# A change to a kernel

A Trainium2 kernel in Tile for eight cores. Each change is traced through the code before it is run; then its result is given, and at the end why.

## The inputs

From the reference program:

~~~python
kernel_name = 'mk_xattn_ffn_d1_seqx_r2_e051df'
~~~

The reference program's inputs, by name, type and shape, before any split over the cores:

~~~text
x: bfloat16 [8, 512, 512]
ctx_1024: bfloat16 [8, 512, 512]
L0_xattn_Wq: bfloat16 [512, 512]
L0_xattn_bq: bfloat16 [512]
L0_xattn_Wk: bfloat16 [512, 512]
L0_xattn_bk: bfloat16 [512]
L0_xattn_Wv: bfloat16 [512, 512]
L0_xattn_bv: bfloat16 [512]
L0_xattn_Wo: bfloat16 [512, 512]
L0_xattn_bo: bfloat16 [512]
L0_ffn_U1: bfloat16 [512, 128]
L0_ffn_V1: bfloat16 [128, 2048]
L0_ffn_b1: bfloat16 [2048]
L0_ffn_U2: bfloat16 [2048, 128]
L0_ffn_V2: bfloat16 [128, 512]
L0_ffn_b2: bfloat16 [512]
~~~

## The kernel

This version passes the check below.

~~~python
import math
import concourse.bass as bass
import concourse.tile as tile
from concourse import mybir
from concourse.libnrt import PhysicalAddress, logical_to_physical_core_id
from concourse.masks import make_identity
from concourse.replica_groups import get_dma_mask_from_physical
BF = mybir.dt.bfloat16
F32 = mybir.dt.float32
ALU = mybir.AluOpType
ACTF = mybir.ActivationFunctionType
POOL = mybir.EngineType.Pool
SP = mybir.EngineType.SP
ENGINES = {
    mybir.EngineType.PE, mybir.EngineType.Activation, mybir.EngineType.DVE, mybir.EngineType.Pool, mybir.EngineType.SP,
}
EPS = 1e-5
MOST = 1e30
def input_shard_spec():
    return {
        "x": (("core_a", "core_b", "hbm"), None, None),
        "ctx_1024": (("core_a", "core_b", "hbm"), None, None),
    }
def _phys(arm, rank):
    return logical_to_physical_core_id(arm.logical - arm.logical % 8 + rank, arm.node_id_4)
def kernel(tc, ins, outs):
    nc = tc.nc
    x, ctx = ins["x"], ins["ctx_1024"]
    Wq, bq = ins["L0_xattn_Wq"], ins["L0_xattn_bq"]
    Wk, bk = ins["L0_xattn_Wk"], ins["L0_xattn_bk"]
    Wv, bv = ins["L0_xattn_Wv"], ins["L0_xattn_bv"]
    Wo, bo = ins["L0_xattn_Wo"], ins["L0_xattn_bo"]
    U1, V1, b1 = ins["L0_ffn_U1"], ins["L0_ffn_V1"], ins["L0_ffn_b1"]
    U2, V2, b2 = ins["L0_ffn_U2"], ins["L0_ffn_V2"], ins["L0_ffn_b2"]
    out = outs[0]
    scale = 1.0 / math.sqrt(32.0)
    with (
        tc.sbuf_pool(name="const", bufs=1) as cp,
        tc.sbuf_pool(name="work", bufs=3) as wp,
        tc.psum_pool(name="ps", bufs=3) as psm,
    ):
        ctxT = cp.tile([128, 4, 512], BF, name="ctxT")
        wkT = cp.tile([128, 4, 512], BF, name="wkT")
        wqT = cp.tile([128, 4, 512], BF, name="wqT")
        wvT = cp.tile([128, 4, 512], BF, name="wvT")
        woT = cp.tile([128, 4, 512], BF, name="woT")
        xs = cp.tile([128, 4, 512], BF, name="xs")
        brow = cp.tile([8, 128], BF, name="brow")
        b1row = cp.tile([16, 128], BF, name="b1row")
        b1p = cp.tile([128, 128], BF, name="b1p")
        ind = cp.tile([128, 4, 4, 128], BF, name="ind")
        bvb = cp.tile([128, 512], BF, name="bvb")
        bob = cp.tile([128, 512], BF, name="bob")
        b2b = cp.tile([128, 512], BF, name="b2b")
        u1 = cp.tile([128, 4, 128], BF, name="u1")
        v1 = cp.tile([128, 2048], BF, name="v1")
        u2 = cp.tile([128, 16, 128], BF, name="u2")
        v2 = cp.tile([128, 512], BF, name="v2")
        ident = cp.tile([128, 128], BF, name="ident")
        mhalf = cp.tile([128, 4], F32, name="mhalf")
        zero = cp.tile([128, 512], BF, name="zero")
        junk = cp.tile([128, 8], F32, name="junk")
        vext = cp.tile([128, 4, 16, 33], BF, name="vext")
        bcol = cp.tile([128, 24], F32, name="bcol")
        xn = cp.tile([128, 4, 512], BF, name="xn")
        xnT = cp.tile([128, 4, 512], BF, name="xnT")
        mv = cp.tile([128, 4, 2], F32, name="mv")
        rstd = cp.tile([128, 4], F32, name="rstd")
        st = cp.tile([128, 4, 6], F32, name="st")
        KT = cp.tile([128, 4, 512], BF, name="KT")
        PA = cp.tile([128, 4, 3 * 512], BF, name="PA")
        PB = cp.tile([128, 4, 7 * 512], BF, name="PB")
        QT = cp.tile([128, 4, 512], BF, name="QT")
        xb = cp.tile([128, 4, 512], F32, name="xb")
        attnT = cp.tile([128, 4, 512], BF, name="attnT")
        res = cp.tile([128, 4, 512], BF, name="res")
        rl = cp.tile([128, 2, 4, 8, 1], F32, name="rl")
        x1 = cp.tile([128, 4, 512], BF, name="x1")
        u1c = cp.tile([128, 4, 128], BF, name="u1c")
        u1m = cp.tile([128, 128], BF, name="u1m")
        mean = cp.tile([128, 128], BF, name="mean")
        x1b = cp.tile([128, 4, 512], F32, name="x1b")
        xn2 = cp.tile([128, 4, 512], BF, name="xn2")
        xn2T = cp.tile([128, 4, 4, 128], BF, name="xn2T")
        mv2 = cp.tile([128, 4, 2], F32, name="mv2")
        st2 = cp.tile([128, 4, 6], F32, name="st2")
        rs2 = cp.tile([128, 4], F32, name="rs2")
        P1 = cp.tile([128, 512], BF, name="P1")
        HT = cp.tile([128, 16, 512], BF, name="HT")
        Q2 = cp.tile([128, 512], BF, name="Q2")
        okm = cp.tile([128, 64], F32, name="okm")
        okb = cp.tile([128, 1], BF, name="okb")
        ones = cp.tile([128, 1], BF, name="ones")
        flag = cp.tile([1, 16], F32, name="flag")
        flags = cp.tile([1, 8, 16], F32, name="flags")
        fsum = cp.tile([1, 1], F32, name="fsum")
        fint = cp.tile([1, 1], mybir.dt.int32, name="fint")
        recv = [cp.tile([128, 7, 512], BF, name=f"recv{i}") for i in range(4)]
        def bcast(v):
            return v.rearrange("(o d) -> o d", o=1).broadcast_to([128, 512])
        def transposed(dst, src, lo, hi, eng=nc.sync):
            eng.dma_start_transpose(out=dst[:, :, lo:hi], in_=src[lo:hi, :])
        sched = tc.manual_schedule(engines=ENGINES)
        sched.__enter__()
        nc.vector.memset(b1p[:], 0.0)
        xr = x[0].rearrange("(a p) d -> p a d", p=128)
        nc.sync.dma_start(out=xs[:, 0:2], in_=xr[:, 0:2])
        nc.vector.memset(junk[:], 0.0)
        nc.vector.memset(zero[:], 0.0)
        nc.scalar.activation(out=junk[:], in_=junk[:], func=ACTF.Exp, scale=1.0)
        transposed(ctxT, ctx[0], 0, 256)
        make_identity(nc, ident[:])
        nc.gpsimd.memset(mhalf[:], -0.5)
        nc.gpsimd.memset(mean[:], 1.0 / 512.0)
        nc.gpsimd.memset(ones[:], 1.0)
        nc.gpsimd.memset(vext[:, :, :, 32:33], 1.0)
        transposed(wkT, Wk, 0, 256)
        transposed(wqT, Wq, 0, 256)
        nc.scalar.activation(out=junk[0:8, :], in_=xs[0:8, 0, 0:8], func=ACTF.Identity, scale=1.0)
        nc.scalar.dma_start(out=brow[0:4, :], in_=bq.rearrange("(a b) -> a b", b=128))
        nc.scalar.dma_start(out=brow[4:8, :], in_=bk.rearrange("(a b) -> a b", b=128))
        nc.scalar.dma_start(out=xs[:, 2:4], in_=xr[:, 2:4])
        transposed(wkT, Wk, 256, 512)
        transposed(wqT, Wq, 256, 512)
        transposed(ctxT, ctx[0], 256, 512)
        transposed(wvT, Wv, 0, 512)
        nc.sync.dma_start(out=bvb[:], in_=bcast(bv))
        transposed(woT, Wo, 0, 512)
        nc.sync.dma_start(out=b1row[:], in_=b1.rearrange("(a b) -> a b", b=128))
        nc.sync.dma_start(out=b1p[0:16, :], in_=b1.rearrange("(a b) -> a b", b=128))
        nc.sync.dma_start(out=bob[:], in_=bcast(bo))
        nc.sync.dma_start(out=u1[:], in_=U1.rearrange("(a p) r -> p a r", p=128))
        nc.sync.dma_start(out=v1[:], in_=V1[:, :])
        nc.sync.dma_start(out=u2[:], in_=U2.rearrange("(a p) r -> p a r", p=128))
        nc.sync.dma_start(out=v2[:], in_=V2[:, :])
        nc.sync.dma_start(out=b2b[:], in_=bcast(b2))
        nc.gpsimd.memset(ind[:], 0.0)
        for _ in range(11):
            w = psm.tile([128, 512], F32, name="warm", tag="m")
            nc.tensor.matmul(w[:], lhsT=zero[:, 0:128], rhs=zero[:], start=True, stop=True)
        def bn1(a):
            nc.vector.bn_stats(out=st[:, a, :], in_=xs[:, a, :])
        def ln1(h):
            bn1(2 * h)
            bn1(2 * h + 1)
            var1(h)
            pow1(h)
        def var1(h):
            a2 = slice(2 * h, 2 * h + 2)
            for a in (2 * h, 2 * h + 1):
                nc.vector.bn_aggr(out=mv[:, a, :], in_=st[:, a, :])
            nc.vector.tensor_scalar(out=rstd[:, a2], in0=mv[:, a2, 1], scalar1=EPS, scalar2=None, op0=ALU.add)
        def pow1(h):
            a2 = slice(2 * h, 2 * h + 2)
            nc.gpsimd.tensor_tensor(out=rstd[:, a2], in0=rstd[:, a2], in1=mhalf[:, 0:2], op=ALU.pow)
        def ln1_apply(a):
            nc.vector.tensor_scalar(
                out=xn[:, a, :], in0=xs[:, a, :], scalar1=mv[:, a, 0:1], scalar2=rstd[:, a : a + 1],
                op0=ALU.subtract, op1=ALU.mult,
            )
        def x_transpose(a):
            xT_e(a, xT_m(a))
        def xT_m(a):
            pt = psm.tile([128, 4, 128], BF, name="ptx", tag="m")
            for d in range(4):
                nc.tensor.transpose(pt[:, d, :], xn[:, a, d * 128 : (d + 1) * 128], ident[:])
            return pt
        def xT_e(a, pt, copy=nc.vector.tensor_copy):
            copy(out=xnT[:, :, a * 128 : (a + 1) * 128], in_=pt[:])
        def proj(g, h, wT, src, dst, bofs, eng):
            if eng == "first":
                p = pool["ob"].tile([128, 512], F32, name="pp", tag="ob")[:, 0:256]
            else:
                p = psm.tile([128, 256], F32, name="pp", tag="m")
            cols = slice(h * 256, h * 256 + 256)
            for d in range(4):
                nc.tensor.matmul(
                    p[:], lhsT=wT[:, d, g * 128 : (g + 1) * 128], rhs=src[:, d, cols], start=(d == 0), stop=(d == 3)
                )
            if eng in ("first", "later"):
                return p
            evac(p, g, h, dst, bofs, eng)
        def evac(p, g, h, dst, bofs, eng):
            cols = slice(h * 256, h * 256 + 256)
            bias = bcol[:, bofs + g : bofs + g + 1]
            if eng == "act":
                nc.scalar.activation(out=dst[:, g, cols], in_=p[:], func=ACTF.Identity, bias=bias, scale=1.0)
            else:
                nc.vector.tensor_scalar(out=dst[:, g, cols], in0=p[:], scalar1=bias, scalar2=None, op0=ALU.add)
        def bias_cols(rows, lo, n):
            bias_e(bias_m(rows, n), lo, n)
        def bias_m(rows, n):
            pt = psm.tile([128, n], BF, name="ptb", tag="m")
            nc.tensor.transpose(pt[:], rows[:], ident[0:n, 0:n])
            return pt
        def bias_e(pt, lo, n):
            nc.vector.tensor_copy(out=bcol[:, lo : lo + n], in_=pt[:])
        def K(g, h, eng="dve"):
            return proj(g, h, wkT, ctxT, KT, 4, eng)
        def Q(g, h, eng="dve"):
            return proj(g, h, wqT, xnT, QT, 0, eng)
        def V(kb):
            VE(kb, VM(kb))
        def VM(kb):
            p = psm.tile([128, 16, 32], F32, name="pv", tag="m")
            for d in range(4):
                nc.tensor.matmul(
                    p[:], lhsT=ctxT[:, d, kb * 128 : (kb + 1) * 128], rhs=wvT[:, d, :], start=(d == 0), stop=(d == 3)
                )
            return p
        def VE(kb, p):
            nc.vector.tensor_tensor(
                out=vext[:, kb, :, 0:32], in0=p[:], in1=bvb[:].rearrange("p (h e) -> p h e", e=32), op=ALU.add
            )
        po = [None] * 4
        pool = {"m": psm}
        def O(i, ds):
            q = slice(i * 128, (i + 1) * 128)
            if ds[0] == 0:
                po[i] = pool["o3" if i == 3 else "m"].tile(
                    [128, 512], F32, name="po", tag="ob" if i == 3 else "m"
                )
            for d in ds:
                nc.tensor.matmul(po[i][:], lhsT=attnT[:, d, q], rhs=woT[:, d, :], start=(d == 0), stop=(d == 3))
        def res1(i):
            nc.vector.tensor_tensor(out=x1[:, i, :], in0=po[i][:], in1=xb[:, i, :], op=ALU.add)
        def bn2(i):
            nc.vector.bn_stats(out=st2[:, i, :], in_=x1[:, i, :])
        def rstd2(i):
            var2(i)
            pow2(i)
        def var2(i):
            nc.vector.bn_aggr(out=mv2[:, i, :], in_=st2[:, i, :])
            r = rs2[:, i : i + 1]
            nc.vector.tensor_scalar(out=r, in0=mv2[:, i, 1:2], scalar1=EPS, scalar2=None, op0=ALU.add)
        def pow2(i):
            r = rs2[:, i : i + 1]
            nc.gpsimd.tensor_tensor(out=r, in0=r, in1=mhalf[:, 0:1], op=ALU.pow)
        def center_m():
            p = psm.tile([128, 128], F32, name="pm", tag="m")
            for d in range(4):
                nc.tensor.matmul(p[:], lhsT=mean[:], rhs=u1[:, d, :], start=(d == 0), stop=(d == 3))
            return p
        def center_e(p):
            nc.vector.tensor_copy(out=u1m[:], in_=p[:])
        def center_p():
            nc.gpsimd.tensor_tensor(
                out=u1c[:], in0=u1[:], in1=u1m[:].rearrange("p (o r) -> p o r", o=1).broadcast_to([128, 4, 128]),
                op=ALU.subtract,
            )
        def ln2(i):
            bn2(i)
            rstd2(i)
        def add_b2(i, eng=nc.gpsimd):
            eng.tensor_tensor(out=x1b[:, i, :], in0=x1[:, i, :], in1=b2b[:], op=ALU.add)
        def add_bo(a):
            nc.gpsimd.tensor_tensor(out=xb[:, a, :], in0=xs[:, a, :], in1=bob[:], op=ALU.add)
        def up_t(i):
            up_te(i, up_tm(i))
        def up_tm(i):
            tp = psm.tile([128, 4, 128], BF, name="tpx", tag="m")
            for d in range(4):
                nc.tensor.transpose(tp[:, d, :], x1[:, i, d * 128 : (d + 1) * 128], ident[:])
            return tp
        def up_te(i, tp, copy=nc.vector.tensor_copy):
            copy(out=xn2T[:, i], in_=tp[:])
        def up_td(i):
            nc.sync.dma_start_transpose(out=xn2T[:, i], in_=x1[:, i, :])
        def up(i):
            pu = up_a(i)
            up_pe(i, up_pm(pu, up_s(i, pu)))
        def up_a(i):
            pu = psm.tile([128, 2, 128], F32, name="pu", tag="m")
            for d in range(4):
                nc.tensor.matmul(pu[:, 0], lhsT=xn2T[:, i, d, :], rhs=u1c[:, d, :], start=(d == 0), stop=(d == 3))
            return pu
        def up_s(i, pu):
            a = wp.tile([128, 128], BF, name="ua")
            nc.vector.tensor_scalar(out=a[:], in0=pu[:, 0], scalar1=rs2[:, i : i + 1], scalar2=None, op0=ALU.mult)
            return a
        def up_pm(pu, a):
            nc.tensor.matmul(pu[:, 1], lhsT=a[:], rhs=ident[:], start=True, stop=True)
            return pu
        def up_pe(i, pu, copy=nc.vector.tensor_copy):
            copy(out=P1[:, i * 128 : (i + 1) * 128], in_=pu[:, 1])
        def hidden(i, cs, mode="f"):
            for f4 in cs:
                gelu(i, f4, hid_m(i, f4, mode), mode)
        def hid_m(i, f4, mode):
            c = slice(i * 128, (i + 1) * 128)
            ph = pool["h"].tile([128, 4, 128], F32, name="ph", tag="h")
            if mode == "f":
                nc.tensor.matmul(ph[:], lhsT=b1p[:], rhs=ind[:, f4], start=True, stop=False)
            for f in range(4):
                ft = f4 * 4 + f
                nc.tensor.matmul(
                    ph[:, f, :], lhsT=v1[:, ft * 128 : (ft + 1) * 128], rhs=P1[:, c],
                    start=mode != "f", stop=(f == 3 or mode != "f"),
                )
            return ph
        def hid_d(i, f4, ph):
            hs = wp.tile([128, 4, 128], F32, name="hs")
            b = bcol[:, 8 + 4 * f4 : 12 + 4 * f4].rearrange("p (f o) -> p f o", o=1).broadcast_to([128, 4, 128])
            nc.vector.tensor_tensor(out=hs[:], in0=ph[:], in1=b, op=ALU.add)
            return hs
        def gelu(i, f4, h, mode):
            c = slice(i * 128, (i + 1) * 128)
            if mode != "b":
                nc.scalar.activation(
                    out=HT[:, f4 * 4 : f4 * 4 + 4, c], in_=h[:], func=ACTF.Gelu_apprx_tanh, scale=1.0
                )
                return
            for f in range(4):
                ft = f4 * 4 + f
                nc.scalar.activation(
                    out=HT[:, ft, c], in_=h[:, f, :], func=ACTF.Gelu_apprx_tanh,
                    bias=bcol[:, 8 + ft : 9 + ft], scale=1.0,
                )
        def down(i):
            pq = None
            for f4 in range(4):
                pq = down_m(i, f4, pq)
            down_e(i, pq)
        def down_m(i, f4, pq):
            c = slice(i * 128, (i + 1) * 128)
            if f4 == 0:
                pq = psm.tile([128, 128], F32, name="pq", tag="m")
            for ft in range(4 * f4, 4 * f4 + 4):
                nc.tensor.matmul(pq[:], lhsT=u2[:, ft, :], rhs=HT[:, ft, c], start=(ft == 0), stop=(ft == 15))
            return pq
        def down_e(i, pq, copy=nc.vector.tensor_copy):
            copy(out=Q2[:, i * 128 : (i + 1) * 128], in_=pq[:])
        def fin(i):
            fin_add(i, fin_mm(i))
        def fin_mm(i):
            py = psm.tile([128, 512], F32, name="py", tag="m")
            nc.tensor.matmul(py[:], lhsT=Q2[:, i * 128 : (i + 1) * 128], rhs=v2[:], start=True, stop=True)
            return py
        def fin_add(i, py):
            nc.vector.tensor_tensor(out=res[:, i, :], in0=py[:], in1=x1b[:, i, :], op=ALU.add)
        def health_a():
            r = rl[:].rearrange("p a g c e -> p (a g c e)")
            nc.vector.tensor_scalar(out=okm[:], in0=r, scalar1=1.0 / MOST, scalar2=None, op0=ALU.is_ge)
            nc.vector.scalar_tensor_tensor(
                out=okm[:], in0=r, scalar=MOST, in1=okm[:], op0=ALU.is_le, op1=ALU.mult
            )
            with nc.allow_low_precision("counts up to 64 are exact in bf16"):
                nc.vector.reduce_sum(out=okb[:], in_=okm[:], axis=mybir.AxisListType.X)
        def health_m():
            p = psm.tile([1, 1], F32, name="pk", tag="m")
            nc.tensor.matmul(p[:], lhsT=okb[:], rhs=ones[:], start=True, stop=True)
            return p
        def health_e(p):
            nc.vector.tensor_scalar(
                out=flag[:], in0=p[:].broadcast_to([1, 16]), scalar1=-1.0, scalar2=8192.0, op0=ALU.mult, op1=ALU.add
            )
        rounds = {
            0: [[(0, 0), (0, 1), (1, 1)], [(1, 0), (2, 0)], [(2, 1), (3, 1), (3, 0)]],
            1: [
                [(0, 2), (0, 0)], [(0, 3), (1, 3), (0, 1)], [(1, 2), (1, 0)], [(2, 2), (1, 1)],
                [(2, 3), (3, 3), (2, 0)], [(3, 2), (2, 1)], [(3, 0), (3, 1)],
            ],
        }
        place = {}
        for h, rs in rounds.items():
            for n, segs in enumerate(rs):
                o = n * 512
                for g, kb in segs:
                    q0 = max(kb * 128, h * 256)
                    place[h, g, kb] = (o, q0)
                    o += (h + 1) * 256 - q0
                assert o == (n + 1) * 512
        groups = [list(range(8))]
        def gather(cc, sems, pieces=range(4)):
            for arm in tc.SwitchCoreId([POOL, SP], n=256):
                me = arm.logical % 8
                root = PhysicalAddress.from_phys(_phys(arm, 0), arm.node_id_4)
                if me == 0:
                    inc = sum(
                        bin(get_dma_mask_from_physical(_phys(arm, r), arm.pa.phys)).count("1") for r in range(1, 8)
                    )
                    def own(i):
                        rows = slice(i * 128, (i + 1) * 128)
                        nc.sync.dma_start(out=out[0, rows, :], in_=res[:, i, :])
                    def theirs(i):
                        rows = slice(i * 128, (i + 1) * 128)
                        if len(sems) == 4:
                            cc.wait_inc(sems[i], inc, acquire=[recv[i][:]])
                        nc.sync.dma_start(out=out[1:8, rows, :].rearrange("r p d -> p r d"), in_=recv[i][:])
                    if pieces[0] == 0:
                        cc.wait_entry_barrier(synchronizes=[r[:] for r in recv])
                        own(0)
                    if len(sems) == 1:
                        cc.wait_inc(sems[0], 4 * inc, acquire=[r[:] for r in recv])
                    for i in pieces:
                        if i > 0:
                            own(i)
                            theirs(i - 1)
                    if pieces[-1] == 3:
                        theirs(3)
                else:
                    for i in pieces:
                        cc.remote_dma(
                            recv[i][:, me - 1, :], res[:, i, :], remote_sem=sems[i % len(sems)],
                            pid=root.pnc, routing_id=root.rid,
                            dma_engine_mask=get_dma_mask_from_physical(arm.pa.phys, root.phys),
                        )
        with (
            tc.psum_pool(name="po", bufs=1) as pso,
        ):
            pool["ob"] = pool["o3"] = pso
            sc = {}
            A, B = (0, 1), (2, 3)
            def SM(h, n, js):
                hi = 256 * (h + 1)
                for half in (A, B):
                    if half[0] in js:
                        t = pool["s"].tile([128, 2, 512], F32, name=f"s{half[0]}", tag=f"s{half[0]}")
                        sc.update({half[0]: t[:, 0], half[1]: t[:, 1], half: t[:]})
                for g, kb in rounds[h][n]:
                    o, q0 = place[h, g, kb]
                    o -= n * 512
                    for j in js:
                        nc.tensor.matmul(
                            sc[j][:, o : o + hi - q0],
                            lhsT=KT[32 * j : 32 * j + 32, g, kb * 128 : (kb + 1) * 128],
                            rhs=QT[32 * j : 32 * j + 32, g, q0:hi],
                            start=True, stop=True,
                        )
            def EX(h, n, js):
                P = PB if h else PA
                nc.scalar.activation(
                    out=P[:, js[0] : js[0] + 2, n * 512 : n * 512 + 512], in_=sc[js], func=ACTF.Exp, scale=scale
                )
            def diags(h, n):
                return [place[h, g, kb][0] for g, kb in rounds[h][n] if place[h, g, kb][1] == kb * 128]
            def sel(h, diag):
                P = PB if h else PA
                while diag:
                    lo = diag.pop(0)
                    w = 1
                    while diag and diag[0] == lo + w * 128:
                        diag.pop(0)
                        w += 1
                    d = P[:, :, lo : lo + w * 128].rearrange("p j (w q) -> p j w q", q=128)
                    nc.gpsimd.affine_select(
                        out=d, in_=d, pattern=[[0, 4], [0, w], [1, 128]], base=0, channel_multiplier=-1,
                        compare_op=ALU.is_ge, fill=0.0,
                    )
            def AV(g, h):
                return AVe(g, h, AVm(g, h))
            def AVm(g, h, js=(0, 1, 2, 3), ob=None):
                if ob is None:
                    ob = pso.tile([128, 512], F32, name="ob", tag="ob")
                P = PB if h else PA
                for b in range(2):
                    q = h * 256 + b * 128
                    at = []
                    for kb in range(2 * h + b + 1):
                        o, q0 = place[h, g, kb]
                        at.append((kb, o + q - q0))
                    for j in js:
                        c = (b * 4 + j) * 33
                        for n, (kb, o) in enumerate(at):
                            nc.tensor.matmul(
                                ob[:, c : c + 33], lhsT=P[:, j, o : o + 128], rhs=vext[:, kb, 4 * g + j, :],
                                start=(n == 0), stop=(n == len(at) - 1),
                            )
                return ob
            def AVe(g, h, ob):
                a = wp.tile([128, 8, 32], BF, name="at")
                o3 = ob[:, 0:264].rearrange("p (h e) -> p h e", e=33)
                r = rl[:, h, g]
                nc.vector.reciprocal(out=r, in_=o3[:, :, 32:33])
                nc.vector.tensor_tensor(out=a[:], in0=o3[:, :, 0:32], in1=r.broadcast_to([128, 8, 32]), op=ALU.mult)
                return a
            def Td(g, h, a):
                nc.sync.dma_start_transpose(
                    out=attnT[:, g, h * 256 : h * 256 + 256].rearrange("p (b q) -> p b q", b=2),
                    in_=a[:].rearrange("p h e -> p (h e)"),
                )
            def Tm(g, h, a):
                if g == 3:
                    tp = pool["o3"].tile([128, 2, 128], BF, name="tpa", tag="ob")
                else:
                    tp = psm.tile([128, 2, 128], BF, name="tpa", tag="m")
                af = a[:].rearrange("p (b h) e -> p b (h e)", b=2)
                for b in range(2):
                    nc.tensor.transpose(tp[:, b, :], af[:, b, :], ident[:])
                return tp
            def Te(g, h, tp, copy):
                copy(
                    out=attnT[:, g, h * 256 : h * 256 + 256].rearrange("p (b q) -> p b q", b=2), in_=tp[:]
                )
            with tc.psum_pool(name="pscore", bufs=1) as pss:
                pool["s"] = pss
                ln1(0)
                nc.gpsimd.affine_select(
                    out=ind[:], in_=ind[:], pattern=[[-4, 4], [-1, 4], [0, 128]], base=0, channel_multiplier=1,
                    compare_op=ALU.not_equal, fill=1.0,
                )
                ln1_apply(0)
                ln1_apply(1)
                k00 = K(0, 0, "first")
                l0 = xT_m(0)
                l1 = xT_m(1)
                xT_e(0, l0, nc.vector.tensor_copy)
                bqt = bias_m(brow, 8)
                bias_e(bqt, 0, 8)
                xT_e(1, l1, nc.scalar.copy)
                k10 = K(1, 0, "later")
                evac(k00, 0, 0, KT, 4, "dve")
                q10 = Q(1, 0, "later")
                q00 = Q(0, 0, "later")
                evac(k10, 1, 0, KT, 4, "dve")
                evac(q10, 1, 0, QT, 0, "act")
                evac(q00, 0, 0, QT, 0, "act")
                bn1(2)
                k20 = K(2, 0, "later")
                SM(0, 0, A + B)
                bn1(3)
                var1(1)
                evac(k20, 2, 0, KT, 4, "act")
                pow1(1)
                EX(0, 0, A)
                q20 = Q(2, 0, "later")
                evac(q20, 2, 0, QT, 0, "dve")
                q30 = Q(3, 0, "later")
                k11 = K(1, 1, "later")
                ln1_apply(3)
                EX(0, 0, B)
                evac(q30, 3, 0, QT, 0, "act")
                k01 = K(0, 1, "later")
                evac(k11, 1, 1, KT, 4, "act")
                evac(k01, 0, 1, KT, 4, "dve")
                SM(0, 1, A + B)
                ln1_apply(2)
                k30 = K(3, 0, "later")
                v0m = VM(0)
                l2 = xT_m(2)
                evac(k30, 3, 0, KT, 4, "dve")
                sel(0, diags(0, 0))
                l3 = xT_m(3)
                EX(0, 1, A)
                EX(0, 1, B)
                VE(0, v0m)
                SM(0, 2, A + B)
                sel(0, diags(0, 1))
                xT_e(3, l3, nc.vector.tensor_copy)
                xT_e(2, l2, nc.vector.tensor_copy)
                v1m = VM(1)
                VE(1, v1m)
                q01 = Q(0, 1, "later")
                EX(0, 2, A)
                q11 = Q(1, 1, "later")
                o00 = AVm(0, 0, A)
                EX(0, 2, B)
                AVm(0, 0, B, o00)
                evac(q01, 0, 1, QT, 0, "dve")
                SM(1, 0, A + B)
                evac(q11, 1, 1, QT, 0, "act")
                EX(1, 0, A)
                a00 = AVe(0, 0, o00)
                q31 = Q(3, 1, "later")
                o10 = AVm(1, 0, A)
                AVm(1, 0, B, o10)
                a10 = AVe(1, 0, o10)
                v3m = VM(3)
                sel(0, diags(0, 2))
                o20 = AVm(2, 0, A)
                EX(1, 0, B)
                SM(1, 1, A + B)
                add_bo(1)
                evac(q31, 3, 1, QT, 0, "dve")
                EX(1, 1, A)
                AVm(2, 0, B, o20)
                Td(1, 0, a10)
                sel(1, diags(1, 0))
                v2m = VM(2)
                q21 = Q(2, 1, "later")
                a20 = AVe(2, 0, o20)
                EX(1, 1, B)
                VE(3, v3m)
                o30 = AVm(3, 0, A)
                Td(0, 0, a00)
                VE(2, v2m)
                add_bo(0)
                AVm(3, 0, B, o30)
                SM(1, 2, A + B)
                a30 = AVe(3, 0, o30)
                k21 = K(2, 1, "later")
                evac(q21, 2, 1, QT, 0, "act")
                sel(1, diags(1, 1))
                add_bo(2)
                k31 = K(3, 1, "later")
                add_bo(3)
                EX(1, 2, B)
                o01 = AVm(0, 1, A)
                mt = center_m()
                EX(1, 2, A)
                Td(2, 0, a20)
                evac(k21, 2, 1, KT, 4, "dve")
                AVm(0, 1, B, o01)
                SM(1, 3, A + B)
                sel(1, diags(1, 2))
                evac(k31, 3, 1, KT, 4, "act")
                O(0, [0])
                Td(3, 0, a30)
                O(0, [1])
                O(0, [2])
                a01 = AVe(0, 1, o01)
                EX(1, 3, A)
                O(0, [3])
                EX(1, 3, B)
                O(1, [0])
                SM(1, 4, A)
                O(1, [1])
                SM(1, 4, B)
                center_e(mt)
                O(1, [2])
                O(1, [3])
                EX(1, 4, A)
                Td(0, 1, a01)
                res1(0)
                up_td(0)
                SM(1, 5, A)
                o11 = AVm(1, 1, A)
                center_p()
                bn2(0)
                AVm(1, 1, B, o11)
                var2(0)
                EX(1, 4, B)
                res1(1)
                sel(1, diags(1, 3))
                sel(1, diags(1, 4))
                up_td(1)
                SM(1, 5, B)
                pow2(0)
                EX(1, 5, A)
                pu0 = up_a(0)
                bn2(1)
                a11 = AVe(1, 1, o11)
                SM(1, 6, A)
                var2(1)
                w0 = up_s(0, pu0)
                o21 = AVm(2, 1, A)
                EX(1, 5, B)
                EX(1, 6, A)
                add_b2(0, nc.vector)
                SM(1, 6, B)
                Td(1, 1, a11)
                up_pm(pu0, w0)
                AVm(2, 1, B, o21)
                up_pe(0, pu0, nc.vector.tensor_copy)
                a21 = AVe(2, 1, o21)
                bt = bias_m(b1row, 16)
                bias_e(bt, 8, 16)
                pu1 = up_a(1)
                EX(1, 6, B)
            with tc.psum_pool(name="ph", bufs=4, reuse_waits="tile") as phh:
                pool["h"] = phh
                h00 = hid_m(0, 0, "d")
                sel(1, diags(1, 5))
                pow2(1)
                O(2, [0])
                o31 = AVm(3, 1, A)
                w1 = up_s(1, pu1)
                AVm(3, 1, B, o31)
                h00 = hid_d(0, 0, h00)
                h01 = hid_m(0, 1, "b")
                up_pm(pu1, w1)
                gelu(0, 0, h00, "d")
                a31 = AVe(3, 1, o31)
                t21 = Tm(2, 1, a21)
                up_pe(1, pu1, nc.vector.tensor_copy)
                h03 = hid_m(0, 3, "b")
                Te(2, 1, t21, nc.vector.tensor_copy)
                h02 = hid_m(0, 2, "d")
                with tc.collective(
                    replica_groups=groups, shared_outs=[flags[:]] + [r[:] for r in recv], sems=5
                ) as cc:
                    t31 = Tm(3, 1, a31)
                    Te(3, 1, t31, nc.vector.tensor_copy)
                    gelu(0, 1, h01, "b")
                    O(2, [1])
                    gelu(0, 3, h03, "b")
                    h02 = hid_d(0, 2, h02)
                    O(2, [2])
                    O(2, [3])
                    add_b2(1)
                    h11 = hid_m(1, 1, "b")
                    O(3, [0])
                    res1(2)
                    h12 = hid_m(1, 2, "b")
                    O(3, [1])
                    xt2 = up_tm(2)
                    bn2(2)
                    O(3, [2])
                    O(3, [3])
                    up_te(2, xt2, nc.vector.tensor_copy)
                    d0 = down_m(0, 0, None)
                    var2(2)
                    gelu(0, 2, h02, "d")
                    pu2 = up_a(2)
                    res1(3)
                    d0 = down_m(0, 1, d0)
                    d0 = down_m(0, 2, d0)
                    add_b2(2)
                    pow2(2)
                    d0 = down_m(0, 3, d0)
                    gelu(1, 2, h12, "b")
                    w2 = up_s(2, pu2)
                    h10 = hid_m(1, 0, "b")
                    bn2(3)
                    up_pm(pu2, w2)
                    gelu(1, 1, h11, "b")
                    up_pe(2, pu2, nc.vector.tensor_copy)
                    down_e(0, d0, nc.scalar.copy)
                    var2(3)
                    h13 = hid_m(1, 3, "b")
                    xt3 = up_tm(3)
                    y0 = fin_mm(0)
                    h20 = hid_m(2, 0, "d")
                    up_te(3, xt3, nc.vector.tensor_copy)
                    h21 = hid_m(2, 1, "b")
                    gelu(1, 0, h10, "b")
                    pu3 = up_a(3)
                    fin_add(0, y0)
                    pow2(3)
                    d1 = down_m(1, 0, None)
                    w3 = up_s(3, pu3)
                    d1 = down_m(1, 1, d1)
                    gelu(1, 3, h13, "b")
                    d1 = down_m(1, 2, d1)
                    d1 = down_m(1, 3, d1)
                    h20 = hid_d(2, 0, h20)
                    h22 = hid_m(2, 2, "f")
                    up_pm(pu3, w3)
                    down_e(1, d1, nc.vector.tensor_copy)
                    y1 = fin_mm(1)
                    gelu(2, 1, h21, "b")
                    gather(cc, cc.sems[0:4], [0])
                    up_pe(3, pu3, nc.vector.tensor_copy)
                    h23 = hid_m(2, 3, "b")
                    gelu(2, 0, h20, "d")
                    h31 = hid_m(3, 1, "d")
                    d2 = down_m(2, 0, None)
                    fin_add(1, y1)
                    d2 = down_m(2, 1, d2)
                    h30 = hid_m(3, 0, "d")
                    h31 = hid_d(3, 1, h31)
                    gelu(2, 2, h22, "f")
                    gelu(2, 3, h23, "b")
                    d2 = down_m(2, 2, d2)
                    gelu(3, 1, h31, "d")
                    h30 = hid_d(3, 0, h30)
                    d2 = down_m(2, 3, d2)
                    health_a()
                    h32 = hid_m(3, 2, "f")
                    down_e(2, d2, nc.scalar.copy)
                    add_b2(3)
                    y2 = fin_mm(2)
                    gather(cc, cc.sems[0:4], [1])
                    gelu(3, 0, h30, "d")
                    h33 = hid_m(3, 3, "f")
                    d3 = down_m(3, 0, None)
                    d3 = down_m(3, 1, d3)
                    fin_add(2, y2)
                    gelu(3, 2, h32, "f")
                    gelu(3, 3, h33, "f")
                    d3 = down_m(3, 2, d3)
                    d3 = down_m(3, 3, d3)
                    down_e(3, d3, nc.vector.tensor_copy)
                    pk = health_m()
                    y3 = fin_mm(3)
                    fin_add(3, y3)
                    health_e(pk)
                    gather(cc, cc.sems[0:4], [2, 3])
                    cc.remote_dma_broadcast_einops(flags[:], flag[:], remote_sem=cc.sems[4], repeat="R p f -> S p R f")
                    cc.wait_inc(cc.sems[4], 16, acquire=[flags[:]])
        nc.vector.reduce_sum(out=fsum[:], in_=flags[:, :, 0], axis=mybir.AxisListType.X)
        nc.vector.tensor_scalar(out=fint[:], in0=fsum[:], scalar1=0.5, scalar2=None, op0=ALU.is_ge)
        bad = nc.values_load(fint[0:1, 0:1], min_val=0, max_val=1)
        with tc.If(bad != 0, preferred_fallthrough_block=False):
            with (
                tc.psum_pool(name="fs", bufs=1) as fs,
                tc.psum_pool(name="fo", bufs=1) as fo,
            ):
                for b in range(4):
                    nk = (b + 1) * 128
                    qs = slice(b * 128, nk)
                    row = wp.tile([128, 16, 32], BF, name="row")
                    for g in range(4):
                        sc = fs.tile([128, 4, 512], F32, name="sc", tag="s")
                        for j in range(4):
                            nc.tensor.matmul(
                                sc[:, j, 0:nk], lhsT=QT[32 * j : 32 * j + 32, g, qs],
                                rhs=KT[32 * j : 32 * j + 32, g, 0:nk], start=True, stop=True,
                            )
                        sm = x1b
                        nc.vector.tensor_copy(out=sm[:, :, 0:nk], in_=sc[:, :, 0:nk])
                        nc.gpsimd.affine_select(
                            out=sm[:, :, qs], in_=sm[:, :, qs], pattern=[[0, 4], [-1, 128]], base=0,
                            channel_multiplier=1, compare_op=ALU.is_ge, fill=-3e38,
                        )
                        mx = wp.tile([128, 4], F32, name="mx")
                        nc.vector.reduce_max(out=mx[:], in_=sm[:, :, 0:nk], axis=mybir.AxisListType.X)
                        nc.vector.tensor_tensor(
                            out=sm[:, :, 0:nk], in0=sm[:, :, 0:nk],
                            in1=mx[:].rearrange("p (h o) -> p h o", o=1).broadcast_to([128, 4, nk]),
                            op=ALU.subtract,
                        )
                        pr = xn2
                        nc.scalar.activation(out=pr[:, :, 0:nk], in_=sm[:, :, 0:nk], func=ACTF.Exp, scale=scale)
                        ob = fo.tile([128, 4, 33], F32, name="fob", tag="o")
                        for j in range(4):
                            tp = psm.tile([128, 4, 128], BF, name="ftp", tag="m")
                            for kb in range(b + 1):
                                nc.tensor.transpose(tp[:, kb, :], pr[:, j, kb * 128 : (kb + 1) * 128], ident[:])
                            pT = wp.tile([128, 4, 128], BF, name="pT")
                            nc.vector.tensor_copy(out=pT[:, 0 : b + 1], in_=tp[:, 0 : b + 1])
                            for kb in range(b + 1):
                                nc.tensor.matmul(
                                    ob[:, j, :], lhsT=pT[:, kb, :], rhs=vext[:, kb, 4 * g + j, :],
                                    start=(kb == 0), stop=(kb == b),
                                )
                        r = wp.tile([128, 4, 1], F32, name="fr")
                        nc.vector.reciprocal(out=r[:], in_=ob[:, :, 32:33])
                        nc.vector.tensor_tensor(
                            out=row[:, 4 * g : 4 * g + 4, :], in0=ob[:, :, 0:32], in1=r[:].broadcast_to([128, 4, 32]),
                            op=ALU.mult,
                        )
                    tp = psm.tile([128, 4, 128], BF, name="ftr", tag="m")
                    rf = row[:].rearrange("p (g h) e -> p g (h e)", g=4)
                    for g in range(4):
                        nc.tensor.transpose(tp[:, g, :], rf[:, g, :], ident[:])
                    nc.vector.tensor_copy(out=attnT[:, :, qs], in_=tp[:])
            with (
                tc.psum_pool(name="fh", bufs=4) as fh,
                tc.psum_pool(name="fq", bufs=1) as fq,
            ):
                pool["h"], pool["o3"] = fh, fq
                for i in range(4):
                    O(i, range(4))
                    res1(i)
                    ln2(i)
                    add_b2(i)
                    up_t(i)
                    up(i)
                    hidden(i, range(4))
                    down(i)
                    fin(i)
            with tc.collective(replica_groups=groups, shared_outs=[r[:] for r in recv], sems=1) as cc:
                gather(cc, cc.sems)
        sched.__exit__(None, None, None)
~~~

## The check

Each version is built for the chip and then run in the instruction-level simulator with its race detector on. The run must end, and the outputs must be finite and agree with the reference within bounds. A version can fail by a data race, a semaphore race, a deadlock, NaN or inf, wrong values, a read of memory that it has not written, or a refusal by the build. The simulator fills memory that was never written with NaN and refuses most reads of bytes that still belong to an earlier tile. Tile gives a tile its slot at its first write; tiles of one tag take their slots in the order in which the code first writes them, while other ready work may be reordered; a deadlock over slots is found when the kernel is built.

## Change 1, to the kernel above

~~~diff
--- before.py
+++ after.py
@@ -95,7 +95,7 @@
         flags = cp.tile([1, 8, 16], F32, name="flags")
         fsum = cp.tile([1, 1], F32, name="fsum")
         fint = cp.tile([1, 1], mybir.dt.int32, name="fint")
-        recv = [cp.tile([128, 7, 512], BF, name=f"recv{i}") for i in range(4)]
+        recv = [cp.tile([128, 7, 512 if i < 3 else 256], BF, name=f"recv{i}") for i in range(5)]
         def bcast(v):
             return v.rearrange("(o d) -> o d", o=1).broadcast_to([128, 512])
         def transposed(dst, src, lo, hi, eng=nc.sync):
@@ -131,9 +131,10 @@
         nc.sync.dma_start(out=bob[:], in_=bcast(bo))
         nc.sync.dma_start(out=u1[:], in_=U1.rearrange("(a p) r -> p a r", p=128))
         nc.sync.dma_start(out=v1[:], in_=V1[:, :])
-        nc.sync.dma_start(out=u2[:], in_=U2.rearrange("(a p) r -> p a r", p=128))
-        nc.sync.dma_start(out=v2[:], in_=V2[:, :])
-        nc.sync.dma_start(out=b2b[:], in_=bcast(b2))
+        def last_loads():
+            nc.sync.dma_start(out=u2[:], in_=U2.rearrange("(a p) r -> p a r", p=128))
+            nc.sync.dma_start(out=v2[:], in_=V2[:, :])
+            nc.sync.dma_start(out=b2b[:], in_=bcast(b2))
         nc.gpsimd.memset(ind[:], 0.0)
         for _ in range(11):
             w = psm.tile([128, 512], F32, name="warm", tag="m")
@@ -332,12 +333,12 @@
             copy(out=Q2[:, i * 128 : (i + 1) * 128], in_=pq[:])
         def fin(i):
             fin_add(i, fin_mm(i))
-        def fin_mm(i):
+        def fin_mm(i, c=slice(0, 512)):
             py = psm.tile([128, 512], F32, name="py", tag="m")
-            nc.tensor.matmul(py[:], lhsT=Q2[:, i * 128 : (i + 1) * 128], rhs=v2[:], start=True, stop=True)
+            nc.tensor.matmul(py[:, c], lhsT=Q2[:, i * 128 : (i + 1) * 128], rhs=v2[:, c], start=True, stop=True)
             return py
-        def fin_add(i, py):
-            nc.vector.tensor_tensor(out=res[:, i, :], in0=py[:], in1=x1b[:, i, :], op=ALU.add)
+        def fin_add(i, py, c=slice(0, 512)):
+            nc.vector.tensor_tensor(out=res[:, i, c], in0=py[:, c], in1=x1b[:, i, c], op=ALU.add)
         def health_a():
             r = rl[:].rearrange("p a g c e -> p (a g c e)")
             nc.vector.tensor_scalar(out=okm[:], in0=r, scalar1=1.0 / MOST, scalar2=None, op0=ALU.is_ge)
@@ -371,7 +372,10 @@
                     o += (h + 1) * 256 - q0
                 assert o == (n + 1) * 512
         groups = [list(range(8))]
-        def gather(cc, sems, pieces=range(4)):
+        def piece(i):
+            b, c = min(i, 3), slice(0, 512) if i < 3 else slice((i - 3) * 256, (i - 2) * 256)
+            return b, slice(b * 128, (b + 1) * 128), c
+        def gather(cc, sems, pieces=range(5)):
             for arm in tc.SwitchCoreId([POOL, SP], n=256):
                 me = arm.logical % 8
                 root = PhysicalAddress.from_phys(_phys(arm, 0), arm.node_id_4)
@@ -380,28 +384,29 @@
                         bin(get_dma_mask_from_physical(_phys(arm, r), arm.pa.phys)).count("1") for r in range(1, 8)
                     )
                     def own(i):
-                        rows = slice(i * 128, (i + 1) * 128)
-                        nc.sync.dma_start(out=out[0, rows, :], in_=res[:, i, :])
+                        b, rows, c = piece(i)
+                        nc.sync.dma_start(out=out[0, rows, c], in_=res[:, b, c])
                     def theirs(i):
-                        rows = slice(i * 128, (i + 1) * 128)
-                        if len(sems) == 4:
+                        b, rows, c = piece(i)
+                        if len(sems) == 5:
                             cc.wait_inc(sems[i], inc, acquire=[recv[i][:]])
-                        nc.sync.dma_start(out=out[1:8, rows, :].rearrange("r p d -> p r d"), in_=recv[i][:])
+                        nc.sync.dma_start(out=out[1:8, rows, c].rearrange("r p d -> p r d"), in_=recv[i][:])
                     if pieces[0] == 0:
                         cc.wait_entry_barrier(synchronizes=[r[:] for r in recv])
                         own(0)
                     if len(sems) == 1:
-                        cc.wait_inc(sems[0], 4 * inc, acquire=[r[:] for r in recv])
+                        cc.wait_inc(sems[0], 5 * inc, acquire=[r[:] for r in recv])
                     for i in pieces:
                         if i > 0:
                             own(i)
                             theirs(i - 1)
-                    if pieces[-1] == 3:
-                        theirs(3)
+                    if pieces[-1] == 4:
+                        theirs(4)
                 else:
                     for i in pieces:
+                        b, rows, c = piece(i)
                         cc.remote_dma(
-                            recv[i][:, me - 1, :], res[:, i, :], remote_sem=sems[i % len(sems)],
+                            recv[i][:, me - 1, :], res[:, b, c], remote_sem=sems[i % len(sems)],
                             pid=root.pnc, routing_id=root.rid,
                             dma_engine_mask=get_dma_mask_from_physical(arm.pa.phys, root.phys),
                         )
@@ -606,6 +611,7 @@
                 evac(k31, 3, 1, KT, 4, "act")
                 O(0, [0])
                 Td(3, 0, a30)
+                last_loads()
                 O(0, [1])
                 O(0, [2])
                 a01 = AVe(0, 1, o01)
@@ -677,7 +683,7 @@
                 Te(2, 1, t21, nc.vector.tensor_copy)
                 h02 = hid_m(0, 2, "d")
                 with tc.collective(
-                    replica_groups=groups, shared_outs=[flags[:]] + [r[:] for r in recv], sems=5
+                    replica_groups=groups, shared_outs=[flags[:]] + [r[:] for r in recv], sems=6
                 ) as cc:
                     t31 = Tm(3, 1, a31)
                     Te(3, 1, t31, nc.vector.tensor_copy)
@@ -739,7 +745,7 @@
                     down_e(1, d1, nc.vector.tensor_copy)
                     y1 = fin_mm(1)
                     gelu(2, 1, h21, "b")
-                    gather(cc, cc.sems[0:4], [0])
+                    gather(cc, cc.sems[0:5], [0])
                     up_pe(3, pu3, nc.vector.tensor_copy)
                     h23 = hid_m(2, 3, "b")
                     gelu(2, 0, h20, "d")
@@ -760,7 +766,7 @@
                     down_e(2, d2, nc.scalar.copy)
                     add_b2(3)
                     y2 = fin_mm(2)
-                    gather(cc, cc.sems[0:4], [1])
+                    gather(cc, cc.sems[0:5], [1])
                     gelu(3, 0, h30, "d")
                     h33 = hid_m(3, 3, "f")
                     d3 = down_m(3, 0, None)
@@ -772,12 +778,14 @@
                     d3 = down_m(3, 3, d3)
                     down_e(3, d3, nc.vector.tensor_copy)
                     pk = health_m()
-                    y3 = fin_mm(3)
-                    fin_add(3, y3)
                     health_e(pk)
-                    gather(cc, cc.sems[0:4], [2, 3])
-                    cc.remote_dma_broadcast_einops(flags[:], flag[:], remote_sem=cc.sems[4], repeat="R p f -> S p R f")
-                    cc.wait_inc(cc.sems[4], 16, acquire=[flags[:]])
+                    y3a = fin_mm(3, slice(0, 256))
+                    fin_add(3, y3a, slice(0, 256))
+                    y3b = fin_mm(3, slice(256, 512))
+                    fin_add(3, y3b, slice(256, 512))
+                    gather(cc, cc.sems[0:5], [2, 3, 4])
+                    cc.remote_dma_broadcast_einops(flags[:], flag[:], remote_sem=cc.sems[5], repeat="R p f -> S p R f")
+                    cc.wait_inc(cc.sems[5], 16, acquire=[flags[:]])
         nc.vector.reduce_sum(out=fsum[:], in_=flags[:, :, 0], axis=mybir.AxisListType.X)
         nc.vector.tensor_scalar(out=fint[:], in0=fsum[:], scalar1=0.5, scalar2=None, op0=ALU.is_ge)
         bad = nc.values_load(fint[0:1, 0:1], min_val=0, max_val=1)
~~~

### Trace

1. The hunks in order.
- `recv`: five tiles; 0 to 2 are [128, 7, 512], 3 and 4 are [128, 7, 256], BF.
- The three loads of `u2`, `v2`, `b2b` are wrapped in `last_loads()`.
- `fin_mm` and `fin_add` take a column slice `c`, default all 512.
- `piece(i)` is new; `gather` defaults to `range(5)`.
- `own`, `theirs`, the wait total (5 × `inc`), the last-piece test (4) and the `remote_dma` operands use `piece`.
- `last_loads()` is called after `Td(3, 0, a30)`.
- The collective has `sems=6`; three `gather` calls pass `cc.sems[0:5]`.
- The tail does `health_e` first, then two half-width pairs of matmul and add, then pieces [2, 3, 4]; flags move to `cc.sems[5]`.

2. Space of `recv`. Before: 4 × 7 × 512 × 2 = 28672 bytes per partition. After: 3 × 7168 + 2 × 3584 = 21504 + 7168 = 28672. There is no growth, so no total is needed. The names `recv0` to `recv4` are distinct, so in a `bufs=1` pool no two of them compete for one slot.

3. Does anything read `u2`, `v2` or `b2b` before the moved loads are written in the code? Reads of `b2b` are in `add_b2`; its first call is `add_b2(0, nc.vector)`, after the `SM(1, 6, A)` line, well after `last_loads()`. Reads of `u2` are in `down_m`, first `d0 = down_m(0, 0, None)` inside the collective. Reads of `v2` are in `fin_mm`, first `y0 = fin_mm(0)`. `center_m` reads `u1`, whose load stayed in place. So each reader follows its writer in trace order, and Tile adds the wait on the DMA's completion. The fallback reads come later still.

4. Can the moved loads block the SP queue in a cycle? Their neighbours are `Td(3, 0, a30)` before and `Td(0, 1, a01)` after. `Td(3, 0)` waits for `a30`, which DVE writes from `o30`; `o30` needs `vext`, `PA` and matmuls whose inputs were loaded at the start. The loads themselves have destinations nobody touched earlier, so they carry no data wait. Nothing upstream of `a30` needs `u2`, `v2` or `b2b`. The queue advances.

5. Do the loads disturb the transposes around them? They are plain copies on the same SP queue. The Trainium skill, on the DMA page, states that two transposing streams must be kept apart, but that a transpose next to ordinary DMAs needs nothing. All transposing DMAs remain on SP, so no second stream has appeared.

6. `piece` by hand. i=0: b=0, rows 0:128, c 0:512. i=2: b=2, rows 256:384, c 0:512. i=3: b=3, rows 384:512, c 0:256. i=4: `min(4, 3)` = 3, rows 384:512, c 256:512. The five pieces cover the 512 × 512 output once each, with no overlap.

7. Shapes in the copies. `own(3)`: `out[0, 384:512, 0:256]` against `res[:, 3, 0:256]`, both [128, 256]. `theirs(4)`: `out[1:8, 384:512, 256:512]` rearranged to [128, 7, 256], against `recv[4][:]`, [128, 7, 256]. `remote_dma` for i=4 at `me`=7: `recv[4][:, 6, :]` is [128, 256], and its source `res[:, 3, 256:512]` is [128, 256]. Index 6 is the last of 7. Destination partitions remain dim 0. All agree.

8. The main gathers. Call [0]: entry barrier, `own(0)`; the loop skips i=0; `pieces[-1]` is 0. Call [1]: `own(1)`, `theirs(0)`. Call [2, 3, 4]: `own(2)`, `theirs(1)`, `own(3)`, `theirs(2)`, `own(4)`, `theirs(3)`, then `theirs(4)`. Each `theirs` is issued once and each own piece once.

9. Semaphores in the main collective. `sems[i % 5]` with i from 0 to 4 gives each piece its own semaphore. Each receives one `remote_dma` from each of seven ranks; `inc` sums the mask bits of those seven routes, and depends on the mask, not on the byte count. Rows still number 128, and the mask does not depend on the narrower columns. `len(sems) == 5` is true for the slice `cc.sems[0:5]`, so the wait is kept. The flags use index 5, the last of 6, outside that slice; the wait for 16 there shares nothing with pieces.

10. Fallback gather. `cc.sems` has length 1, so `theirs` does not wait, and `wait_inc(sems[0], 5 * inc, ...)` runs once before the loop. Seven senders each send five pieces, all to `sems[0]`, totalling 5 × `inc`. That equals the wait, and no smaller total can be taken for completion of all. The fallback collective's `shared_outs` lists every `recv`, including `recv[4]`, so the peers' reuse of those bytes after the main output copies is ordered the way it is for the others.

11. PSUM slots of tag "m" in the tail, three slots. First writes in order: d2, y2, d3, pk, y3a, y3b. With d2, y2, d3 holding the three, pk takes d2's slot after `down_e(2, ...)`; y3a takes y2's after `fin_add(2, y2)`; y3b takes d3's after `down_e(3, ...)`. All three releasing reads precede the takers in the code, and none depends on y3a or y3b. Does one more tile tip this into a deadlock? PE order is d3, pk, y3a, y3b; DVE order is `fin_add(2)`, `down_e(3)`, `health_e`, add a, add b. Every wait points backward.

12. The half tiles. `fin_mm(3, slice(0, 256))` writes `py[:, 0:256]` with `start=True`, and `fin_add` reads exactly 0:256. The second tile has 256:512 written and read alone. The unwritten halves are never read. Both sit in separate banks, so the matmul of y3b may overlap the DVE read of y3a without the bank collision that the Trainium skill's PSUM page warns of. Output `res[:, 3, 0:256]` and `res[:, 3, 256:512]` both exist before the last gather; `x1b[:, 3]` comes from `add_b2(3)` above. One PSUM input on DVE is legal.

13. `health_e(pk)` moved earlier: it reads `pk`, written by the line above, and writes `flag`, read only by the broadcast. In the fallback, `fin(i)` uses the default full slice.

14. Weighing: indices, totals and slots agree on every path, and no unordered access appeared. The riskiest new access is the fifth remote write into `recv[4]` read by `theirs(4)`; it is closed by `cc.wait_inc(sems[i], inc, acquire=[recv[i][:]])` on its own semaphore. How the builder treats six collective semaphores is not printed, though the Trainium skill counts 256 in the core. The forecast is a pass.

Verdict before the run: it passes the check (chance of passing: 92 in 100).

### Result

The version passed the check.

## Why change 1 passed

A near version read memory that it had not written, or went out of bounds:

~~~text
concourse.bass_interp.WorkerFailure: Worker process crashed during simulation: 1 (exit code 1), 2 (exit code 1), 3 (exit code 1), 4 (exit code 1), 5 (exit code 1), 6 (exit code 1), 7 (exit code 1), 8 (exit code 1)
Worker 1 raised RuntimeError: Attempt to read data for sbuf tensor b2b_115 (id: 18) accessed memory that's uninitialized
(The other workers' errors are in this exception's `raised`, and on stderr.)
~~~

From that version to this one:

~~~diff
--- before.py
+++ after.py
@@ -612,4 +612,5 @@
                 O(0, [0])
                 Td(3, 0, a30)
+                last_loads()
                 O(0, [1])
                 O(0, [2])
@@ -779,5 +780,4 @@
                     pk = health_m()
                     health_e(pk)
-                    last_loads()
                     y3a = fin_mm(3, slice(0, 256))
                     fin_add(3, y3a, slice(0, 256))
~~~

The easiest place to break this change was the position of the three wrapped loads. As traced, a tile's reader is tied only to writes that the code has already issued. Tile tracks dependencies by access history, so a load placed after its reader becomes a later write and not its source.

In the passing version `last_loads()` stands just after `Td(3, 0, a30)`. The first reader of `b2b` is `add_b2(0, nc.vector)`, which comes after `SM(1, 6, A)`. The first reader of `u2` is `down_m(0, 0, None)`, and of `v2` `fin_mm(0)`, both inside the collective. All three follow the loads.

The near version called `last_loads()` only after `health_e(pk)`. There `add_b2(0, nc.vector)` reads bytes no earlier line has written, and the message names exactly that tile: `sbuf tensor b2b_115` is `uninitialized`. `u2` and `v2` would also have been read too early; the message stops at `b2b`.

The rest agrees: five pieces cover the output once, each with its own semaphore, with flags on `cc.sems[5]`. In the fallback 5 × `inc` matches five sends from each of seven ranks on one semaphore. Whether the fallback arm ran is not shown.

On a chip. No chip run of this version is shown, and a pass in the simulator leaves that open.

The trace in hindsight. The forecast was right. Step 3 decided it: it placed the first reader of each of the three tiles after the moved loads, the point where the near version failed. Step 10 has a false phrase: "`theirs` does not wait, and `wait_inc(sems[0], 5 * inc, ...)` runs once". By the settled facts `wait_inc` executes nothing by default; it declares the count, and each `theirs` copy, which reads a `recv` named in `acquire`, is what waits for 5 × `inc`. The total was right. Step 9 rested the unchanged increment on the mask bits without seeing the `remote_dma` code; the pass settles it for the main gather in the simulator only. Step 14's doubt about six semaphores is settled: the build accepted them. Step 1 overstates one hunk: the wait total and the last-piece test only changed their numbers, to 5 and 4, and do not use `piece`.

To carry over. When loads are moved later in a Tile kernel, find the first reader of every tile they fill in code order and check that the new place precedes it, including early helpers such as `add_b2(0, nc.vector)`.
